# A change to a kernel

A Trainium2 kernel in Tile. Each change is traced through the code before it is run; then its result is given, and at the end why.

## The inputs

From the reference program:

~~~python
kernel_name = 'mk_gnn_ffn_d4_gnn_r8_5af5a5'
~~~

The reference program's inputs, by name, type and shape:

~~~text
x: float32 [1250, 512]
src: int32 [20000]
dst: int32 [20000]
edge_attr_4: float32 [20000, 4]
L0_gnn_W: float32 [512, 512]
L0_gnn_b: float32 [512]
L0_ffn_gate_w: float32 [8, 512]
L0_ffn_gate_b: float32 [8]
L0_ffn_w1: float32 [8, 512, 2048]
L0_ffn_b1: float32 [8, 2048]
L0_ffn_w2: float32 [8, 2048, 512]
L0_ffn_b2: float32 [8, 512]
L1_gnn_W: float32 [512, 512]
L1_gnn_W_edge: float32 [4, 512]
L1_gnn_att_src: float32 [4, 128]
L1_gnn_att_dst: float32 [4, 128]
L1_gnn_att_edge: float32 [4, 128]
L1_gnn_bias: float32 [512]
L1_gnn_gamma: float32 [512]
L1_gnn_beta: float32 [512]
L1_ffn_Wr: float32 [512, 8]
L1_ffn_br: float32 [8]
L1_ffn_W1: float32 [8, 512, 256]
L1_ffn_b1: float32 [8, 256]
L1_ffn_W2: float32 [8, 256, 512]
L1_ffn_b2: float32 [8, 512]
L2_gnn_W1: float32 [512, 1024]
L2_gnn_att_src1: float32 [4, 256]
L2_gnn_att_dst1: float32 [4, 256]
L2_gnn_b1: float32 [1024]
L2_gnn_W2: float32 [1024, 1024]
L2_gnn_att_src2: float32 [4, 256]
L2_gnn_att_dst2: float32 [4, 256]
L2_gnn_b2: float32 [1024]
L2_gnn_fcW: float32 [1024, 512]
L2_gnn_fcb: float32 [512]
L2_ffn_gfc1_w: float32 [512, 512]
L2_ffn_gfc1_b: float32 [512]
L2_ffn_gfc2_w: float32 [8, 512]
L2_ffn_gfc2_b: float32 [8]
L2_ffn_W1: float32 [256, 512]
L2_ffn_b1: float32 [256]
L2_ffn_W2: float32 [512, 256]
L2_ffn_b2: float32 [512]
L2_ffn_ln_g: float32 [512]
L2_ffn_ln_b: float32 [512]
L2_ffn_tv_W1: float32 [8, 256, 512]
L2_ffn_tv_b1: float32 [8, 256]
L2_ffn_tv_W2: float32 [8, 512, 256]
L2_ffn_tv_b2: float32 [8, 512]
L2_ffn_tv_ln_g: float32 [8, 512]
L2_ffn_tv_ln_b: float32 [8, 512]
L3_gnn_W_self: float32 [512, 512]
L3_gnn_W_neigh: float32 [512, 512]
L3_gnn_bias: float32 [512]
L3_gnn_gamma: float32 [512]
L3_gnn_beta: float32 [512]
L3_ffn_W_router: float32 [512, 32]
L3_ffn_b_router: float32 [32]
L3_ffn_W_up: float32 [8, 512, 1365]
L3_ffn_b_up: float32 [8, 1365]
L3_ffn_W_down: float32 [32, 1365, 512]
L3_ffn_b_down: float32 [32, 512]
~~~

## The kernel

This version passes the check below. Parts that the changes do not touch are left out, as marked.

~~~python
from contextlib import ExitStack
from types import SimpleNamespace
import concourse.bass as bass
import concourse.tile as tile
from concourse import mybir
from concourse._compat import with_exitstack
from concourse.masks import make_identity
F32 = mybir.dt.float32
F16 = mybir.dt.float16
BF16 = mybir.dt.bfloat16
I32 = mybir.dt.int32
U32 = mybir.dt.uint32
U16 = mybir.dt.uint16
AF = mybir.ActivationFunctionType
OP = mybir.AluOpType
AX = mybir.AxisListType
ds = bass.ds
N = 1250
E = 20000
D = 512
P = 125
NT = N // P
EJ = E // P
GS = 512
NG = 50
NM = 46
# ... lines 27 to 31 left out
class Net:
    def __init__(self, ctx, tc, a):
# ... lines 34 to 37 left out
        self.stream("wst")
# ... lines 39 to 54 left out
        self.bgrp = c.tile([1, NG], I32, name="bgrp")
        self.wa = [c.tile([128, kt, 8], F32, name=f"wa{j}") for j, kt in ((1, 4), (2, 8))]
        self.mbd = tc.dram_tile([N, N], BF16, name="mbd")
    def pool(self, ctx, name, bufs=1, side=None):
        return ctx.enter_context(self.tc.tile_pool(name=name, bufs=bufs, side=side, reuse_waits="tile"))
    def stream(self, name):
        self.wctx = ExitStack()
        self.wst = self.pool(self.wctx, name, bufs=4)
    def bank(self, name):
        return self.psum.tile([128, 512], F32, name=name, tag="b")
    def weights(self, src, p, n, name, queue=None):
        w = self.wst.tile([128, 2048], F32, name=name, tag="w")
        dst = w[:p, :n]
        if len(src.shape) == 3:
            dst = dst.rearrange("p (k n) -> p k n", k=src.shape[1])
        (queue or self.nc.sync).dma_start(dst, src)
        return dst
# ... lines 72 to 129 left out
    def l0_gnn(self, done):
        nc, tc, a, X, ES, SI = self.nc, self.tc, self.a, self.X, self.ES, self.SI
        W1 = N + 1
        with ExitStack() as ctx:
# ... lines 134 to 139 left out
            with ExitStack() as c2:
                table, rowi = self.grouped(c2)
                w = self.wst.tile([128, 2048], F32, name="g0w", tag="w").rearrange("p (k n) -> p k n", k=4)
                held = [self.wst.tile([128, 2048], F32, name="held", tag="w") for _ in range(3)]
                def records(g):
                    o = nc.sync.value_load(rowi[0:1, g:g + 1], min_val=0, max_val=E)
                    nc.sync.dma_start(ES[:, 4 * g:4 * g + 4, :].rearrange("p t r -> p (t r)"),
                                      table[ds(o, GS), :].rearrange("(p t) r -> p (t r)", p=128))
                for g in range(18):
                    records(g)
                r = self.pool(c2, "ring")
# ... lines 151 to 178 left out
                def counted(g):
# ... lines 180 to 184 left out
                    b = nc.scalar.value_load(self.bgrp[0:1, g:g + 1], min_val=0, max_val=NT - 1)
                    for i, (c0, cn) in enumerate(cols):
                        nc.scalar.copy(S[:, ds(b, 1), c0:c0 + cn], pss[i][:P, None, :cn])
# ... lines 188 to 226 left out
                ET = mybir.EngineType
                with self.rest([ET.PE, ET.DVE, ET.Activation]):
# ... lines 229 to 231 left out
            with ExitStack() as c2:
                r = self.pool(c2, "g0r", bufs=2)
                one = self.pool(c2, "g0d")
# ... lines 235 to 307 left out
    def topk(self, p, wm, ne, k, rows, name, dup=False):
# ... lines 309 to 313 left out
        with ExitStack() as c2:
            q = self.pool(c2, name + "_t")
# ... lines 316 to 329 left out
        idx = p.tile([rows, nr, ne], I32, name=name + "_idx")
# ... lines 331 to 351 left out
        nc, tc, a, X, ne = self.nc, self.tc, self.a, self.X, 8
# ... lines 353 to 374 left out
    def l0_ffn(self, route, nxt):
        nc, tc, a, X = self.nc, self.tc, self.a, self.X
        ne, cap, hid = 8, 187, 2048
        nf = hid // 128
        rows = [(0, 128), (128, cap - 128)]
        xnd, xd = self.f0.xnd, self.f0.xd
        with ExitStack() as ctx:
# ... lines 382 to 392 left out
            for t in range(NT):
                nc.vector.tensor_scalar(nv[:, t, 0:1], self.iota_p[:P, :], float(t * P), None, OP.add)
            spare = p.tile([128, 2], F32, name="f0spare")
            for r in range(2):
                nc.vector.tensor_scalar(spare[:, r:r + 1], self.iota_p, float(N + 128 * r), None, OP.add)
            with ExitStack() as c2:
                pr = self.softmax(c2, self.f0, ne, "f0r")
                q = self.pool(c2, "f0q")
# ... lines 401 to 424 left out
            gi = p.tile([128, ne, 2], I32, name="f0gi")
            si = p.tile([128, ne, 2], I32, name="f0si")
# ... lines 427 to 451 left out
            def turned(e):
                xgt[e] = q.tile([128, 4, cap], F32, name="f0xgt")
                for k in range(4):
                    ps = self.bank("f0_ps")
                    for r, (r0, rn) in enumerate(rows):
                        nc.tensor.transpose(ps[:, r0:r0 + rn], xgs[e][r][:rn, k * 128:(k + 1) * 128],
                                            self.ident[:rn, :rn])
                    self.copy(xgt[e][:, k, :], ps[:, :cap])
            def up(e, c):
                if c == 0:
                    ht[e] = q.tile([128, nf, cap], F32, name="f0ht")
                w = self.weights(a["L0_ffn_w1"][e, c], 128, 2048, "f0w1").rearrange("p (k n) -> p k n", k=4)
                for f in range(4):
                    ps = self.bank("f0_ps1")
                    for k in range(4):
                        nc.tensor.matmul(ps[:, :cap], lhsT=w[:, k, f * 128:(f + 1) * 128],
                                         rhs=xgt[e][:, k, :], start=k == 0, stop=k == 3)
                    ft = 4 * c + f
                    nc.scalar.activation(ht[e][:, ft, :], ps[:, :cap], AF.Gelu, bias=b1[:, e, ft:ft + 1])
            def down(e):
                acc[e] = [self.bank(f"f0_acc{d}") for d in range(4)]
                for c in range(4):
                    w = self.weights(a["L0_ffn_w2"][e, c], 128, 2048, "f0w2").rearrange("p (f n) -> p f n", f=4)
                    for f in range(4):
                        for d in range(4):
                            nc.tensor.matmul(acc[e][d][:, :cap], lhsT=w[:, f, d * 128:(d + 1) * 128],
                                             rhs=ht[e][:, 4 * c + f, :], start=c == 0 and f == 0, stop=c == 3 and f == 3)
# ... lines 479 to 505 left out
            turned(0)
            for e in range(ne):
                up(e, 0)
# ... lines 509 to 513 left out
                for c in range(1, 4):
                    up(e, c)
                if e + 1 < ne:
                    turned(e + 1)
                prepare(e)
                down(e)
# ... lines 520 to 532 left out
    def l1_start(self, ctx):
# ... lines 534 to 543 left out
        f.ctx = ExitStack()
# ... lines 545 to 558 left out
        def prepare(e):
            if e == 1:
                wt = self.weights(a["L1_gnn_WT"].rearrange("p h k -> p (h k)"), 128, 2048, "g1wt")
# ... lines 562 to 577 left out
                nc.vector.tensor_scalar(em[:, 0, :], ps[:, 48:52], 1.0 / E, None, OP.mult)
# ... lines 579 to 584 left out
        def later(i, xt):
            if i == 0:
                f.w = self.weights(a["L1_gnn_W"].rearrange("(k p) n -> p k n", p=128), 128, 2048, "g1w")
# ... lines 588 to 610 left out
    def l1_gnn(self, nxt):
# ... lines 612 to 616 left out
        with ExitStack() as c2:
            self.l1_edges(c2)
        self.stream("wst2")
        done = self.l1_route(nxt)
        with ExitStack() as c2:
            q = self.pool(c2, "g1f")
            q2 = self.pool(c2, "g1f2", bufs=2)
            bb = self.rowbc(q, a["L1_gnn_bias"], D, "g1b")
            gam = q.tile([128, 4], F32, name="g1gam")
            nc.gpsimd.dma_start(gam, a["L1_gnn_gamma"])
            den = q.tile([P, NT, nh], F32, name="g1den")
            nc.vector.tensor_scalar(den, ACC[:, :, :, ch], 1e-16, None, OP.add)
            nc.vector.reciprocal(den, den)
            ps = self.bank("g1_ps3")
            for h in range(nh):
                for i in range(NT):
                    nc.tensor.matmul(ps[:, h * ch:(h + 1) * ch], lhsT=den[:, i, h:h + 1].to_broadcast([P, 128]),
                                     rhs=ACC[:, i, h, 0:ch], start=i == 0, stop=i == NT - 1)
            O = self.f1.norm.xn
            for i in range(NT):
                ov = O[:, i, :].rearrange("p (h c) -> p h c", h=nh)
                if i % 3:
                    nc.vector.tensor_tensor(ov, ACC[:, i, :, 0:ch], den[:, i, :, None].to_broadcast([P, nh, ch]), OP.mult)
                else:
                    for h in range(nh):
                        nc.scalar.activation(ov[:, h], ACC[:, i, h, 0:ch], AF.Copy, scale=den[:, i, h:h + 1])
            mu = q.tile([128, D], F32, name="g1mu")
            nc.vector.scalar_tensor_tensor(mu, ps, 1.0 / N, bb, OP.mult, OP.add)
            nc.vector.tensor_tensor(mu, bb, mu, OP.subtract)
            ps = self.bank("g1_ps4")
            for i in range(NT):
                nc.vector.tensor_tensor(O[:, i, :], O[:, i, :], mu[:P, :], OP.add)
                sq = q2.tile([P, D], F32, name="g1sq")
                nc.scalar.activation(sq, O[:, i, :], AF.Square)
                nc.tensor.matmul(ps, lhsT=self.ones[:P, :], rhs=sq, start=i == 0, stop=i == NT - 1)
            row = q.tile([1, D], F32, name="g1row")
            nc.vector.tensor_copy(row, ps[0:1, :])
            ps = self.bank("g1_ps6")
            for b in range(4):
                nc.tensor.matmul(ps[:, b:b + 1], lhsT=row[:, b * 128:(b + 1) * 128], rhs=self.ones[0:1, 0:1],
                                 start=True, stop=True)
            var = q.tile([128, 4], F32, name="g1var")
            nc.vector.tensor_scalar(var, ps[:, 0:4], 1.0 / N, EPS, OP.mult, OP.add)
            rs = q.tile([128, 4], F32, name="g1rs")
            self.rsqrt(q, rs, var, "g1")
            nc.vector.tensor_tensor(rs, rs, gam, OP.mult)
            dg = q.tile([128, 4, 128], F32, name="g1dg")
            nc.vector.tensor_tensor(dg, self.ident[:, None, :].to_broadcast([128, 4, 128]),
                                    rs[:, :, None].to_broadcast([128, 4, 128]), OP.mult)
            ps = self.bank("g1_ps5")
            nc.tensor.matmul(ps, lhsT=self.ones, rhs=dg.rearrange("p b n -> p (b n)"), start=True, stop=True)
            for i in range(NT):
                nc.vector.tensor_tensor(O[:, i, :], O[:, i, :], ps[:P, :], OP.mult)
                nc.vector.tensor_tensor(X[:, i, :], X[:, i, :], O[:, i, :], OP.add)
                done(i)
    def l1_route(self, ctx):
        nc, a, X, ne = self.nc, self.a, self.X, 8
        f = self.f1 = SimpleNamespace()
        p = f.p = self.pool(ctx, "f1")
        f.xnd = self.tc.dram_tile([N, D], F32, name="f1xn")
        f.norm = Norm(self, ctx, "f1n", keep="rows", scalar=True)
        f.wr = p.tile([128, 4, ne], F32, name="f1wr")
        nc.gpsimd.dma_start(f.wr, a["L1_ffn_Wr"].rearrange("(k p) e -> p k e", p=128))
        f.br = self.rowbc(p, a["L1_ffn_br"], ne, "f1br")
        f.logits = {}
        def later(i, xt):
            if not f.logits:
                f.logits[0] = self.bank("f1_ps")
            for k in range(4):
                nc.tensor.matmul(f.logits[0][:P, i * ne:(i + 1) * ne], lhsT=xt[:, k, :],
                                 rhs=f.wr[:, k, :], start=k == 0, stop=k == 3)
        xts = {}
        def done(i):
            if not f.norm.pair(i, X):
                return
            for j in (i - 1, i):
                nc.gpsimd.dma_start(f.xnd[j * P:(j + 1) * P, :], f.norm.xn[:, j, :])
                xts[j] = f.norm.turned(j)
            for j in (i - 3, i - 2):
                if j >= 0:
                    later(j, xts.pop(j))
            if i == NT - 1:
                for j in (i - 1, i):
                    later(j, xts.pop(j))
# ... lines 701 to 712 stand in the diff
            lt = p.tile([128, 128], F32, name="f1lt")
            nc.vector.tensor_scalar(lt, self.iota[:, :128], self.iota_p, None, OP.is_gt)
            fl = p.tile([P, ne, NT], F32, name="f1fl")
            nc.vector.memset(fl, 1.0)
            nc.vector.memset(fl[:, :, 0:1], 0.0)
            lg = p.tile([P, NT, ne], F32, name="f1lg")
            nc.vector.tensor_tensor(lg, self.f1.logits[0][:P, :NT * ne].rearrange("p (t e) -> p t e", t=NT),
                                    self.f1.br[:P, None, :].to_broadcast([P, NT, ne]), OP.add)
            m8 = p.tile([P, NT, 8], F32, name="f1m8")
            i8 = p.tile([P, NT, 8], U32, name="f1i8")
            for i in range(NT):
                nc.vector.max(m8[:, i, :], lg[:, i, :])
                nc.vector.max_index(i8[:, i, :], m8[:, i, :], lg[:, i, :])
            i1 = p.tile([P, NT], F32, name="f1i1")
            nc.vector.tensor_copy(i1, i8[:, :, 0])
            mk = p.tile([P, ne, NT], F32, name="f1mk")
            nc.vector.tensor_tensor(mk, i1[:, None, :].to_broadcast([P, ne, NT]),
                                    self.iota[:P, :ne, None].to_broadcast([P, ne, NT]), OP.is_equal)
            mkf = mk.rearrange("p e t -> p (e t)")
            ps = self.bank("f1_ps0")
            nc.tensor.matmul(ps[:P, :ne * NT], lhsT=lt[:P, :P], rhs=mkf, start=True, stop=True)
            ps2 = self.bank("f1_ps1")
            nc.tensor.matmul(ps2[:P, :ne * NT], lhsT=self.ones[:P, :P], rhs=mkf, start=True, stop=True)
            tot = p.tile([P, ne, NT], F32, name="f1tot")
            nc.vector.tensor_copy(tot.rearrange("p e t -> p (e t)"), ps2[:P, :ne * NT])
            inc = p.tile([P, ne, NT], F32, name="f1inc")
            nc.vector.tensor_tensor_scan(inc.rearrange("p e t -> p (e t)"), fl.rearrange("p e t -> p (e t)"),
                                         tot.rearrange("p e t -> p (e t)"), 0.0, OP.mult, OP.add)
            n1 = p.tile([P, ne], F32, name="f1n1")
            nc.vector.tensor_scalar(n1, inc[:, :, NT - 1], 127.0, None, OP.add)
            ni = p.tile([P, ne], I32, name="f1ni")
            nc.vector.tensor_copy(ni, n1)
            gi = p.tile([P, ne], I32, name="f1gi")
            nc.vector.tensor_scalar(gi, ni, 7, None, OP.logical_shift_right)
            gn = p.tile([P, ne], F32, name="f1gn")
# ... lines 748 to 753 stand in the diff
            es = p.tile([1, ng], F32, name="f1es")
            nc.vector.tensor_reduce(es, eg, AX.X, OP.add)
            nc.vector.tensor_scalar(es, es, float(ne - 1), None, OP.min)
            ei = p.tile([1, ng], I32, name="f1ei")
            nc.vector.tensor_copy(ei, es)
            nc.vector.tensor_tensor(gend, gend, gn, OP.subtract)
            nc.vector.tensor_tensor(inc, inc, tot, OP.subtract)
            nc.vector.scalar_tensor_tensor(inc, gend[:, :, None].to_broadcast([P, ne, NT]), 128.0, inc,
                                           OP.mult, OP.add)
            nc.vector.tensor_tensor(inc.rearrange("p e t -> p (e t)"), inc.rearrange("p e t -> p (e t)"),
                                    ps[:P, :ne * NT], OP.add)
            nc.vector.tensor_tensor(inc, inc, mk, OP.mult)
            pos = p.tile([P, NT], F32, name="f1pos")
            nc.vector.tensor_reduce(pos, inc.rearrange("p e t -> p t e"), AX.X, OP.add)
            posi = p.tile([P, NT], I32, name="f1posi")
            nc.vector.tensor_copy(posi, pos)
            qi = p.tile([P, 2, NT], I32, name="f1qi")
            nc.vector.tensor_scalar(qi[:, 0], posi, 127, None, OP.bitwise_and)
            nc.vector.tensor_scalar(qi[:, 1], posi, 7, None, OP.logical_shift_right)
            qf = p.tile([P, 2, NT], F32, name="f1qf")
            nc.vector.tensor_copy(qf, qi)
            sl = p.tile([P, NT, 128], F16, name="f1sl")
            nc.vector.tensor_tensor(sl, self.iota[:P, None, :128].to_broadcast([P, NT, 128]),
                                    qf[:, 0, :, None].to_broadcast([P, NT, 128]), OP.is_equal)
            gr = p.tile([P, NT, ng], F32, name="f1gr")
            nc.vector.tensor_tensor(gr, self.iota[:P, None, :ng].to_broadcast([P, NT, ng]),
                                    qf[:, 1, :, None].to_broadcast([P, NT, ng]), OP.is_equal)
            gn16 = p.tile([P, NT, ng], F16, name="f1gn16")
            nc.vector.tensor_tensor(gn16, gr, nid[:, :, None].to_broadcast([P, NT, ng]), OP.mult)
            ps = self.bank("f1_ps5")
            for t in range(NT):
                nc.tensor.matmul(ps[:, :ng], lhsT=sl[:, t, :], rhs=gn16[:, t, :], start=t == 0, stop=t == NT - 1)
# ... lines 786 to 796 stand in the diff
                ps = self.bank("f1_ps2")
                for k in range(4):
                    nc.tensor.transpose(ps[:, k * 128:(k + 1) * 128], xg[g][:, k * 128:(k + 1) * 128], self.ident)
                xt[g] = q.tile([128, 4, 128], F32, name="f1xt")
                self.copy(xt[g].rearrange("p k n -> p (k n)"), ps)
            def up(g):
                w1 = w[g][:, :4 * hid].rearrange("p (k n) -> p k n", k=4)
                ps = self.bank("f1_ps3")
                for f in range(2):
                    for k in range(4):
                        nc.tensor.matmul(ps[:, f * 128:(f + 1) * 128], lhsT=w1[:, k, f * 128:(f + 1) * 128],
                                         rhs=xt[g][:, k, :], start=k == 0, stop=k == 3)
                h[g] = q.tile([128, 2, 128], F32, name="f1h")
                for f in range(2):
                    nc.scalar.activation(h[g][:, f, :], ps[:, f * 128:(f + 1) * 128], AF.Relu,
                                         bias=b[g][:, D + f:D + f + 1])
            def down(g):
                w2 = w[g][:, 4 * hid:4 * hid + 2 * D].rearrange("p (k n) -> p k n", k=2)
                ps = self.bank("f1_ps4")
                for f in range(2):
                    nc.tensor.matmul(ps, lhsT=h[g][:, f, :], rhs=w2[:, f, :], start=f == 0, stop=f == 1)
                y = q.tile([128, D], F32, name="f1y")
# ... lines 819 to 831 stand in the diff
            for i in range(NT):
                o = q2.tile([P, D], F32, name="f1og")
                self.gather(o, ys, posi[:, i:i + 1])
                nc.vector.tensor_tensor(X[:, i, :], X[:, i, :], o, OP.add)
                done(i)
    def row_to_dram(self, pool, dst, src, n, name):
        row = pool.tile([8, N], F32, name=name, tag="row")[:n, :]
        for c0, cn in CHUNKS:
            ps = self.bank(name + "_ps")
            for i in range(cn // P):
                self.nc.tensor.transpose(ps[:n, i * P:(i + 1) * P], src[:, c0 // P + i, :], self.ident[:P, :P])
            self.copy(row[:, c0:c0 + cn], ps[:n, :cn])
        self.nc.gpsimd.dma_start(dst, row)
    def gat(self, HT, H, kt, wa, W, bias, name):
        nc, tc = self.nc, self.tc
        nh = 4
        thirds = [(0, 417), (417, 417), (834, 416)]
        asd = tc.dram_tile([2 * nh, N], F32, name=name + "_as")
        qd = tc.dram_tile([2 * nh, N], F32, name=name + "_qd")
        dd = tc.dram_tile([2 * nh, N], F32, name=name + "_dd")
        with ExitStack() as ctx:
            p = self.pool(ctx, name)
            bc = p.tile([128, 2 * nh], F32, name=name + "_b")
            nc.gpsimd.dma_start(bc, bias)
            AC = p.tile([P, NT, 2 * nh], F32, name=name + "_ac")
            A8 = p.tile([P, NT, nh], F32, name=name + "_a8")
            A2 = p.tile([P, NT, nh], F32, name=name + "_a2")
            Q = p.tile([P, NT, nh, 2], F32, name=name + "_q")
            mx = p.tile([P, NT, nh], F32, name=name + "_mx")
            tiny = p.tile([128, 1], F32, name=name + "_tiny")
            nc.vector.memset(tiny, 1e-16)
            rows = self.wst.tile([128, 2048], F32, name=name + "_rows", tag="w")[:2 * nh, :N]
            qm = self.pool(ctx, name + "m", bufs=3)
            qt = self.pool(ctx, name + "t", bufs=7)
            def wide(rows, what):
                return qt.tile([rows, N], F32, name=name + what, tag="t")
            pss = [self.bank(f"{name}_ps{c}") for c in range(3)]
            for k in range(kt):
                for c, (c0, cn) in enumerate(thirds):
                    nc.tensor.matmul(pss[c][:2 * nh, :cn], lhsT=wa[:, k, :], rhs=HT[:, k, c0:c0 + cn],
                                     start=k == 0, stop=k == kt - 1)
            for c, (c0, cn) in enumerate(thirds):
                nc.scalar.copy(rows[:, c0:c0 + cn], pss[c][:2 * nh, :cn])
            nc.sync.dma_start(asd, rows)
            asb = []
            for h in range(nh):
                t = wide(128, "_asb")
                nc.sync.dma_start(t, asd[h:h + 1, :].to_broadcast([128, N]))
                asb.append(t[:P, :])
            ps = self.bank(name + "_ps4")
            for i in range(NT):
                nc.tensor.transpose(ps[:P, i * 8:i * 8 + 8], rows[:, i * P:(i + 1) * P], self.ident[:8, :8])
            nc.vector.tensor_copy(AC, ps[:P, :NT * 8].rearrange("p (t e) -> p t e", t=NT))
            nc.vector.tensor_scalar(A8, AC[:, :, 0:nh], 0.8, None, OP.mult)
            nc.vector.tensor_scalar(A2, AC[:, :, 0:nh], 0.2, None, OP.mult)
            ws = [[self.weights(W[hf, g], 128, 2048, name + "w").rearrange("p (k n) -> p k n", k=4)
                   for g in range(kt // 4)] for hf in range(2)]
            def maxima(h0, tiles=range(NT)):
                if h0 not in junks:
                    junks[h0] = wide(P, "_junk")
                junk = junks[h0]
                for i in tiles:
                    mb = qm.tile([P, N], BF16, name=name + "_mb")
                    nc.gpsimd.dma_start(mb, self.mbd[i * P:(i + 1) * P, :])
                    for h in (h0, h0 + 1):
                        nc.vector.tensor_tensor_reduce(junk, mb, asb[h], 1.0, -3e38, OP.add, OP.max,
                                                       accum_out=mx[:, i, h:h + 1])
                if tiles[-1] < NT - 1:
                    return
                m, d, q = mx[:, :, h0:h0 + 2], AC[:, :, nh + h0:nh + h0 + 2], Q[:, :, h0:h0 + 2, :]
                nc.vector.tensor_tensor(m, m, d, OP.add)
                nc.vector.scalar_tensor_tensor(m, m, 0.2, m, OP.mult, OP.max)
                nc.vector.tensor_tensor(q[:, :, :, 0], d, m, OP.subtract)
                nc.vector.scalar_tensor_tensor(q[:, :, :, 1], d, 0.2, m, OP.mult, OP.subtract)
            junks = {}
            def turned(h0):
                q = Q[:, :, h0:h0 + 2, :]
                qr = wide(4, "_qr")
                for c0, cn in CHUNKS:
                    ps = self.bank(name + "_ps5")
                    for i in range(cn // P):
                        nc.tensor.transpose(ps[:4, i * P:(i + 1) * P],
                                            q[:, c0 // P + i].rearrange("p h j -> p (h j)"), self.ident[:P, :P])
                    nc.scalar.copy(qr[:, c0:c0 + cn], ps[:4, :cn])
                nc.sync.dma_start(qd[2 * h0:2 * h0 + 4, :], qr)
# ... lines 917 to 924 left out
            def terms(h):
                qb[h] = []
                for j in range(2):
                    t = self.wst.tile([128, 2048], F32, name=name + "_qb", tag="w")[:, :N]
# ... lines 929 to 933 left out
            turned(0)
# ... lines 935 to 1017 left out
            for n, (h, s) in enumerate(steps):
                if late and n < 5:
                    maxima(2, range(2 * n, 2 * n + 2))
                if n == 5:
                    turned(2)
# ... lines 1023 to 1037 left out
    def l2_norm(self, ctx):
# ... lines 1039 to 1042 left out
        f.ctx = ExitStack()
        nm = Norm(self, f.ctx, "g2n", side="right", scalar=True)
        def done(i):
            if nm.pair(i, X):
                for j in (i - 1, i):
                    nm.turned(j, f.HT[:, 0:4, j * P:(j + 1) * P])
        return done
    def l2_gnn(self, ctx, nxt):
        nc, a, X, HT = self.nc, self.a, self.X, self.g2.HT
        self.g2.ctx.close()
        with ctx:
            with ExitStack() as c2:
                q = self.pool(c2, "g2h")
# ... lines 1056 to 1059 left out
            with ExitStack() as c2:
                q = self.pool(c2, "g2f", side="right")
# ... lines 1062 to 1065 left out
                ws = [self.weights(fw[c], 128, 2048, "g2fw") for c in range(2)]
# ... lines 1067 to 1081 left out
    def l2_start(self, ctx):
        nc, a, ne = self.nc, self.a, 8
# ... lines 1084 to 1102 left out
        for r, nm in ((0, "b"), (32, "g")):
            base = self.rowbc(p, a["L2_ffn_ln_" + nm], D, "f2ln" + nm)
            nc.gpsimd.dma_start(tv[r:r + 8, :], a["L2_ffn_tv_ln_" + nm])
            f.ln[nm] = base, tv, r
    def merged_norm(self, nm):
        nc = self.nc
        base, tv, r = self.f2.ln[nm]
# ... lines 1110 to 1115 left out
    def l2_ffn(self, start):
        nc, a, X, f2 = self.nc, self.a, self.X, self.f2
        ne, hid = 8, 256
        gb1, g2w, g2b, g2c, b1, tb1, tb2, p = f2.gb1, f2.g2w, f2.g2b, f2.g2c, f2.b1, f2.tb1, f2.tb2, f2.p
        XN, XNT = f2.norm.xn, f2.norm.xnt
        with ExitStack() as ctx:
            for i in range(NT):
                f2.norm.turned(i)
            w = self.weights(a["L2_ffn_gfc1_w"].rearrange("(k p) n -> p k n", p=128), 128, 2048, "f2gw")
# ... lines 1125 to 1152 left out
            c2 = ExitStack()
            t2 = self.pool(c2, "f2t", bufs=4, side="right")
            for nm, kt in (("W1", 4), ("W2", 2)):
                m[nm] = p.tile([128, 4 * hid], F32, name="f2m" + nm).rearrange("p (k n) -> p k n", k=kt)
                nc.sync.dma_start(m[nm], a["L2_ffn_" + nm].rearrange("(k p) n -> p k n", p=128))
                tv = a["L2_ffn_tv_" + nm].rearrange("e (k p) n -> e p k n", p=128)
                for e in range(0, ne, 2):
                    t = (self.wst if nm == "W1" else t2).tile([128, 2, kt, 4 * hid // kt], F32, name="f2tv", tag="w")
                    for j in range(2):
                        nc.sync.dma_start(t[:, j], tv[e + j])
                        tvs[nm, e + j] = t[:, j]
            def merged(nm, c0, c1):
                o = m[nm][:, :, c0:c1]
                for e in range(ne):
                    nc.vector.scalar_tensor_tensor(o, tvs[nm, e][:, :, c0:c1], g[:, e:e + 1], o, OP.mult, OP.add)
            h = p.tile([128, 2, N], F32, name="f2h")
            def up(f):
                for c0, cn in CHUNKS:
                    ps = self.bank("f2_ps4")
                    for k in range(4):
                        nc.tensor.matmul(ps[:, :cn], lhsT=m["W1"][:, k, f * 128:(f + 1) * 128],
                                         rhs=XNT[:, k, c0:c0 + cn], start=k == 0, stop=k == 3)
                    nc.scalar.activation(h[:, f, c0:c0 + cn], ps[:, :cn], AF.Relu, bias=b1[:, f:f + 1])
# ... lines 1176 to 1178 left out
            up(0)
            merged("W1", 128, 256)
            up(1)
# ... lines 1182 to 1188 left out
            c2.close()
            done = start()
            nm = Norm(self, ctx, "f2l", bufs=2)
            for i in range(NT):
# ... lines 1193 to 1198 left out
                self.add_normed(nm, i, XN[:, i, :], lng)
                done(i)
    def add_normed(self, nm, i, h, gamma):
        nc, X = self.nc, self.X
        o = nm.tile(i, h, o=h)
        nc.vector.tensor_tensor(o, o, gamma[:P, :], OP.mult)
        nc.vector.tensor_tensor(X[:, i, :], X[:, i, :], o, OP.add)
    def l3_start(self, ctx):
# ... lines 1207 to 1210 left out
        wn = self.weights(a["L3_gnn_W_neigh"].rearrange("(k p) n -> p k n", p=128), 128, 2048, "g3wn")
        ws = self.weights(a["L3_gnn_W_self"].rearrange("(k p) n -> p k n", p=128), 128, 2048, "g3ws")
# ... lines 1213 to 1235 left out
    def l3_gnn(self, done):
        nc, X, f = self.nc, self.X, self.g3
        with ExitStack() as ctx:
            q = self.pool(ctx, "g3q", bufs=2)
            nm = Norm(self, ctx, "g3l", bufs=2)
            for i in range(NT):
# ... lines 1242 to 1248 left out
                self.add_normed(nm, i, h, f.gam)
                done(i)
    def l3_route(self, ctx, out):
        nc, tc, a, X, ne = self.nc, self.tc, self.a, self.X, 32
# ... lines 1253 to 1273 left out
    def l3_ffn(self, out, route):
        nc, tc, a, X = self.nc, self.tc, self.a, self.X
        ne, gs, k, ff = 32, 4, 39, 1365
# ... lines 1277 to 1280 left out
        with ExitStack() as ctx:
# ... lines 1282 to 1285 left out
            with ExitStack() as c2:
                pr = self.softmax(c2, self.f3, ne, "f3r")
# ... lines 1288 to 1290 left out
            ng = ne // gs
# ... lines 1292 to 1306 left out
            def up(g, c):
                if c == 0:
                    ht[g] = q.tile([128, nf, gs * k], F32, name="f3ht")
                    nc.gpsimd.memset(ht[g][64:96, nf - 1, :], 1.0)
                f0 = 4 * c
                cn = min(512, ff - f0 * 128)
                w = self.weights(a["L3_ffn_W_up"][g, :, 4 * f0 * 128:4 * (f0 * 128 + cn)], 128, 4 * cn, "f3wu")
                w = w.rearrange("p (k n) -> p k n", k=4)
                for f in range(f0, min(f0 + 4, nf)):
                    ps = self.bank("f3_ps1")
                    o = (f - f0) * 128
                    for i in range(4):
                        nc.tensor.matmul(ps[:fr[f], :gs * k], lhsT=w[:, i, o:o + fr[f]], rhs=xgt[g][:, i, :],
                                         start=i == 0, stop=i == 3)
                    nc.scalar.activation(ht[g][:fr[f], f, :], ps[:fr[f], :gs * k], AF.Silu,
                                         bias=bu[:fr[f], g, f:f + 1])
            def down(g, ph):
                j0 = ph // 2 * 2
                f0, f1 = halves[ph % 2]
                if ph % 2 == 0:
                    acc[g, j0] = self.bank("f3_ps2")
                ps = acc[g, j0]
                ws = []
                for j in range(j0, j0 + 2):
                    e = g * gs + j
                    w = wdp.tile([128, 6, D], F32, name="f3wd")
                    full = min(f1, nf - 1) - f0
                    nc.sync.dma_start(w[:, :full, :].rearrange("p f n -> p (f n)"),
                                      a["L3_ffn_W_down"][e, :, f0 * D:(f0 + full) * D])
                    if f1 == nf:
                        nc.sync.dma_start(w[:96, full, :], a["L3_ffn_W_down_last"][e])
                    ws.append(w)
                for f in range(f0, f1):
                    n = 128 if f < nf - 1 else 96
                    for h in range(2):
                        j = j0 + h
                        nc.tensor.matmul(ps[64 * h:64 * h + k, :], lhsT=ht[g][:n, f, j * k:(j + 1) * k],
                                         rhs=ws[h][:n, f - f0, :], start=f == 0, stop=f == nf - 1)
                if ph % 2:
                    for h in range(2):
                        e = g * gs + j0 + h
                        y = q.tile([k, D], F32, name=f"f3y{h}")
                        nc.vector.tensor_scalar(y, ps[64 * h:64 * h + k, :], sel[64 * h:64 * h + k, 0, e:e + 1], None,
                                                OP.mult)
                        self.scatter_add(out, idx[:k, 0, e:e + 1], y)
            gathered(0)
            for c in range(3):
                up(0, c)
            gathered(1)
            for g in range(ng):
                for ph in range(4):
                    down(g, ph)
                    if ph < 3 and g + 1 < ng:
                        up(g + 1, ph)
                    if ph == 1 and g + 2 < ng:
                        gathered(g + 2)
    def edge_bits(self):
# ... lines 1364 to 1369 left out
        with ExitStack() as c3:
            r = self.pool(c3, "g1b")
            d0 = r.tile([128, ST], F32, name="g1d0")
            nc.vector.tensor_scalar(d0, ES[:, :, 1], float(2 ** nb - 1), None, OP.min)
            x = r.tile([128, ST], I32, name="g1x0")
            nc.vector.tensor_copy(x, d0)
            xp = r.tile([128, 1], I32, name="g1xp0")
# ... lines 1377 to 1379 left out
            nc.vector.memset(T[:, :, 2 * nb:nr], -float(nb) * C)
# ... lines 1381 to 1386 left out
            xs = [x, r.tile([128, ST], I32, name="g1x1")]
            for b in range(nb):
# ... lines 1389 to 1392 left out
                yp = r.tile([128, 1], I32, name=f"g1yp{b}")
# ... lines 1394 to 1405 left out
    def l1_edges(self, ctx):
# ... lines 1407 to 1420 left out
        def gathers(g, after=False):
            G = gq.tile([128, 4, tw], F32, name="G")
            ix, o = SI, 4 * g
            if after:
                ix, o = q8.tile([128, 4], I32, name="ix"), 0
# ... lines 1426 to 1452 left out
        def turned(g):
            for k in range(4):
                nc.tensor.transpose(tr[:P, k * 128:(k + 1) * 128], st[g]["oh"][:, k, :], self.ident)
            ohT = st[g]["ohT"] = q4.tile([P, GS], F32, name="ohT")
            nc.scalar.copy(ohT, tr[:P, :])
# ... lines 1458 to 1461 left out
        def maxima(g):
# ... lines 1463 to 1468 left out
            b = v["b"] = nc.vector.value_load(self.bgrp[0:1, g:g + 1], min_val=0, max_val=NT - 1)
            M = AM[:, ds(b, 1), nh:]
            nc.vector.tensor_tensor(gm, gm, AM[:, ds(b, 1), 0:nh], OP.add)
# ... lines 1472 to 1475 left out
            nc.vector.tensor_copy(mn, AM[:, ds(b, 1), :])
# ... lines 1477 to 1480 left out
        def fetched(g):
            for k in range(4):
                nc.tensor.matmul(mg[:, g % 2 * 4 + k, :], lhsT=st[g]["ohT"][:, k * 128:(k + 1) * 128],
                                 rhs=st[g]["mn"][:, 0, :], start=True, stop=True)
# ... lines 1485 to 1510 left out
        def added(g):
            b, co = st.pop(g)["b"], pr[g // 2]["co"][:, g % 2, :]
            for h in range(nh):
                dst = ACC[:, ds(b, 1), h, :]
# ... lines 1515 to 1524 left out
        E = mybir.EngineType
        with self.tc.manual_schedule(engines={E.DVE, E.Activation, E.PE}):
            for j in range(2):
                gathers(j)
            for i in range(-2, NP + 1):
# ... lines 1530 to 1542 left out
                one(turned, i + 1, 0)
# ... lines 1544 to 1559 left out
                one(turned, i + 1, 1)
                at(coded, i + 2)
                for j in range(2):
                    one(fetched, i + 1, j)
# ... lines 1564 to 1568 left out
        with self.rest([E.PE, E.DVE, E.Activation, E.Pool]):
            for i in range(NP, NG // 2):
# ... lines 1571 to 1575 left out
                for g in (2 * i, 2 * i + 1):
                    turned(g)
                    spread(g)
                    maxima(g)
                for g in (2 * i, 2 * i + 1):
                    fetched(g)
# ... lines 1582 to 1587 left out
    def rest(self, engines):
        E = mybir.EngineType
        flag = self.nc.values_load(self.more[0:1, 0:1], engines=engines, min_val=0, max_val=NG - NM)
        return self.tc.If(flag != 0)
    def edges(self, ctx):
        p = self.pool(ctx, "edges", side="right")
        self.ES = p.tile([128, ST, REC], F32, name="ES")
        self.SI = p.tile([128, ST], I32, name="SI")
        self.first = p.tile([128, NG], F32, name="first")
        self.more = p.tile([1, 1], I32, name="more")
        self.easum = p.tile([80, 4], F32, name="easum")
    def l2_scores(self, p):
        nc, a = self.nc, self.a
        n = 0
        for c, kt in enumerate((4, 8)):
# ... lines 1603 to 1607 left out
            for b0 in range(0, 8, nb):
                w = self.weights(a[f"L2_gnn_WT{c + 1}"][b0 // nb], 128, 2048, "wa_w").rearrange("p (b k) -> p b k", b=nb)
# ... lines 1610 to 1621 left out
    def slots(self, p, wm, cap, name, between):
        nc = self.nc
        ne, nj = 8, 16
        S1 = p.tile([P, NT, ne], F32, name=name + "_s1")
        with ExitStack() as c2:
            c2.enter_context(self.tc.manual_schedule(engines={mybir.EngineType.PE}))
            q = self.pool(c2, name + "s")
            pi = q.tile([128, 1], I32, name=name + "_pi")
            nc.vector.tensor_copy(pi, self.iota_p)
            j = q.tile([128, 1], I32, name=name + "_j")
            nc.vector.tensor_scalar(j, pi, nj - 1, None, OP.bitwise_and)
            ei = q.tile([128, 1], I32, name=name + "_ei")
# ... lines 1634 to 1637 left out
            nc.vector.tensor_scalar(lo, ef, float(nj), None, OP.mult)
# ... lines 1639 to 1641 left out
            nc.vector.tensor_scalar(same, dif, float(nj), None, OP.is_lt)
            nc.vector.scalar_tensor_tensor(same, dif, 0.0, same, OP.is_ge, OP.mult)
            base = q.tile([128, 1], I32, name=name + "_base")
            nc.vector.memset(base, 0)
            V = q.tile([128, N], F32, name=name + "_v")
            wr = q.tile([P, NT, ne, nj], F32, name=name + "_wr")
            nc.vector.tensor_copy(wr, wm[:, :, :, None].to_broadcast([P, NT, ne, nj]))
            for c0, cn in CHUNKS:
                ps = self.bank(name + "_ps")
                for i in range(cn // P):
                    nc.tensor.transpose(ps[:, i * P:(i + 1) * P], wr[:, c0 // P + i].rearrange("p e j -> p (e j)"),
# ... lines 1653 to 1655 left out
            T = q.tile([128, 1], I32, name=name + "_t")
            cnt = q.tile([128, 1], F32, name=name + "_cnt")
            ge = q.tile([128, 1], F32, name=name + "_ge")
            top = q.tile([128, 1], I32, name=name + "_top")
            for sh in (26, 22, 18, 14, 10, 6, 2, 0):
# ... lines 1661 to 1664 left out
                nc.vector.tensor_scalar(ge, cnt, float(cap), 1.0 if sh else 0.25, OP.is_ge, OP.mult)
# ... lines 1666 to 1673 left out
            nc.vector.tensor_scalar(n1, n1, -1.0, float(cap), OP.mult, OP.add)
# ... lines 1675 to 1692 left out
    def grouped(self, ctx):
        nc, tc, a = self.nc, self.tc, self.a
        EP, EQ = 80, E // 80
        table = tc.dram_tile([E + GS, REC], F32, name="table")
        p = self.pool(ctx, "ord")
        di = p.tile([EP, EQ + 1], I32, name="di")
        si = p.tile([EP, EQ], I32, name="si")
# ... lines 1700 to 1709 left out
        nc.sync.dma_start(table[E:, :].rearrange("(p t) r -> p t r", p=128), none)
# ... lines 1711 to 1717 left out
        nc.scalar.dma_start(table[:E, :].rearrange("(p j) r -> p (j r)", p=EP), rec.rearrange("p j r -> p (j r)"))
# ... lines 1719 to 1722 left out
        for b in range(1, NT):
            nc.vector.tensor_scalar(ge, df[:, :EQ], float(P * b), None, OP.is_ge, OP.add, accum_out=cn[:, b - 1:b])
        ps = self.bank("ord_ps")
        nc.tensor.matmul(ps[:, :NT], lhsT=self.ones[:EP, :], rhs=cn, start=True, stop=True)
        wrong = p.tile([1, 1], I32, name="wrong")
        nc.vector.tensor_copy(wrong, ps[0:1, NT - 1:NT])
        G = p.tile([128, NT + 1], F32, name="G")
        nc.vector.memset(G[:, 0:1], float(E))
# ... lines 1731 to 1734 left out
        ngi = p.tile([128, NT], I32, name="ngi")
        nc.vector.tensor_scalar(ngi, cnt, float(GS - 1), float(GS), OP.add, OP.max)
        nc.vector.tensor_scalar(ngi, ngi, 9, None, OP.logical_shift_right)
        ng = p.tile([128, NT], F32, name="ng")
        nc.vector.tensor_copy(ng, ngi)
        start = p.tile([128, NT], F32, name="start")
        nc.vector.tensor_tensor_scan(start, self.ones[:, :NT], ng, 0.0, OP.mult, OP.add)
        nc.vector.tensor_tensor(start, start, ng, OP.subtract)
        nc.vector.tensor_tensor(self.more, start[0:1, NT - 1:], ng[0:1, NT - 1:], OP.add)
        nc.vector.tensor_scalar(self.more, self.more, NM, -NM, OP.max, OP.add)
        off = p.tile([128, NT], F32, name="off")
        nc.vector.tensor_scalar(off, G[:, :NT], -1.0, float(E), OP.mult, OP.add)
        w = p.tile([128, NT], F32, name="w")
        nc.vector.scalar_tensor_tensor(w, start, -float(GS), off, OP.mult, OP.add)
# ... lines 1749 to 1759 left out
        nc.vector.scalar_tensor_tensor(row, self.iota[:, :NG], float(GS), row, OP.mult, OP.add)
        rowi = p.tile([1, NG], I32, name="rowi")
        nc.vector.tensor_scalar(rowi, row[0:1, :], float(E), None, OP.min)
# ... lines 1763 to 1767 left out
        nc.vector.tensor_scalar(first, gb, -1.0, float(P), OP.add, OP.mult)
        ET = mybir.EngineType
        flag = nc.values_load(wrong[0:1, 0:1], engines=[ET.Pool, ET.DVE, ET.PE], min_val=0, max_val=E)
        with tc.If(flag != 0):
            with ExitStack() as c2:
                q = self.pool(c2, "rank")
# ... lines 1774 to 1780 left out
                for b in range(NT):
                    nc.vector.tensor_scalar(oh, df[:, :EQ], float(P * b), None, OP.is_ge)
                    nc.vector.scalar_tensor_tensor(oh, df[:, :EQ], float(P * (b + 1)), oh, OP.is_lt, OP.mult)
# ... lines 1784 to 1787 left out
                add = q.tile([EP, NT], F32, name="add")
# ... lines 1789 to 1792 left out
                for b in range(NT):
                    nc.vector.tensor_scalar(oh, df[:, :EQ], float(P * b), None, OP.is_ge)
                    nc.vector.scalar_tensor_tensor(oh, df[:, :EQ], float(P * (b + 1)), oh, OP.is_lt, OP.mult)
                    nc.vector.scalar_tensor_tensor(oh, sc[:, b, :], add[:, b:b + 1], oh, OP.add, OP.mult)
                    nc.vector.tensor_tensor(pos, pos, oh, OP.add)
                posi = q.tile([EP, EQ], I32, name="posi")
# ... lines 1799 to 1806 left out
class Norm:
# ... lines 1808 to 1849 left out
    def tile(self, i, x, vector=False, o=None):
        self.stats(i, x)
        self.scales(i, i + 1)
        return self.out(i, x, vector, o)
# ... lines 1854 to 1860 left out
    def lagged(self, i, later):
        if i > 0:
            self.turns[i - 1] = self.turned(i - 1)
        if i > 1:
            later(i - 2, self.turns.pop(i - 2))
        if i == NT - 1:
            self.turns[i] = self.turned(i)
            for j in (i - 1, i):
                later(j, self.turns.pop(j))
    def turned(self, i, t=None):
        o, nc = self.outs.pop(i), self.n.nc
        ps = self.n.bank(self.name + "_ps")
        for k in range(4):
            nc.tensor.transpose(ps[:, k * P:(k + 1) * P], o[:, k * 128:(k + 1) * 128], self.n.ident[:P, :P])
        if t is not None:
            pass
        elif self.xnt is not None:
            t = self.xnt[:, :, i * P:(i + 1) * P]
        else:
            t = self.q.tile([128, 4, P], F32, name=self.name + "_t")
        (nc.scalar.copy if self.scalar else self.n.copy)(t, ps[:, :4 * P].rearrange("p (k n) -> p k n", k=4))
        return t
@with_exitstack
def tile_gnn(ctx: ExitStack, tc: tile.TileContext, a, out: bass.AP):
    n = Net(ctx, tc, a)
    f1, g2, f2, g3 = ExitStack(), ExitStack(), ExitStack(), ExitStack()
    with ExitStack() as c2:
        n.edges(c2)
        route = ExitStack()
        n.l0_gnn(n.l0_start(route))
        n.l0_ffn(route, c2)
# ... lines 1892 to 1897 left out
    route = ExitStack()
# ... lines 1899 to 1920 left out
def _layout_l1f(i):
# ... lines 1922 to 1924 left out
    i["L1_ffn_w"] = np.concatenate([
# ... lines 1926 to 1987 left out
~~~

## The check

Each version is built for the chip and then run in the instruction-level simulator with its race detector on. The run must end, and the outputs must be finite and agree with the reference within bounds. A version can fail by a data race, a semaphore race, a deadlock, NaN or inf, wrong values, a read of memory that it has not written, or a refusal by the build. The simulator fills memory that was never written with NaN and refuses most reads of bytes that still belong to an earlier tile. Tile gives a tile its slot at its first write; tiles of one tag take their slots in the order in which the code first writes them, while other ready work may be reordered; a deadlock over slots is found when the kernel is built.

## Change 1, to the kernel above

~~~diff
--- before.py
+++ after.py
@@ -701,12 +701,16 @@
         return done
     def l1_ffn(self, done):
         nc, tc, a, X = self.nc, self.tc, self.a, self.X
-        ne, hid, ng = 8, 256, 17
+        ne, hid, ng, nm = 8, 256, 17, 13
         ys = tc.dram_tile([ng * 128, D], F32, name="f1ys")
         with ExitStack() as ctx:
             p, xnd = self.f1.p, self.f1.xnd
             q = self.pool(ctx, "f1q", bufs=2)
             w4 = self.pool(ctx, "f1w", bufs=4)
+            z = p.tile([128, D], F32, name="f1z")
+            nc.vector.memset(z, 0.0)
+            for g in range(nm, ng):
+                nc.gpsimd.dma_start(ys[g * 128:(g + 1) * 128, :], z)
             nid = p.tile([P, NT], F32, name="f1nid")
             for t in range(NT):
                 nc.vector.tensor_scalar(nid[:, t:t + 1], self.iota_p[:P, :], float(t * P), None, OP.add)
@@ -748,6 +752,8 @@
             nc.vector.tensor_copy(gn, gi)
             gend = p.tile([P, ne], F32, name="f1gend")
             nc.vector.tensor_tensor_scan(gend, self.ones[:P, :ne], gn, 0.0, OP.mult, OP.add)
+            more = p.tile([1, 1], I32, name="f1more")
+            nc.vector.tensor_scalar(more, gend[0:1, ne - 1:], float(nm), -float(nm), OP.max, OP.add)
             eg = p.tile([1, ng, ne], F32, name="f1eg")
             nc.vector.tensor_tensor(eg, self.iota[0:1, :ng, None].to_broadcast([1, ng, ne]),
                                     gend[0:1, None, :].to_broadcast([1, ng, ne]), OP.is_ge)
@@ -786,11 +792,12 @@
             node = p.tile([128, ng], I32, name="f1node")
             nc.vector.tensor_copy(node, ps[:, :ng])
             xg, xt, w, b, h = {}, {}, {}, {}, {}
-            def fetched(g):
+            def fetched(g, w4, wst):
                 xg[g] = w4.tile([128, D], F32, name="f1xg")
                 self.gather(xg[g], xnd, node[:, g:g + 1])
                 r = nc.sync.value_load(ei[0:1, g:g + 1], min_val=0, max_val=ne - 1)
-                w[g] = self.weights(a["L1_ffn_w"][ds(r, 1), :, :].rearrange("o p n -> (o p) n"), 128, 4 * hid + 2 * D, "f1w")
+                w[g] = wst.tile([128, 2048], F32, name="f1w", tag="w")[:, :4 * hid + 2 * D]
+                nc.sync.dma_start(w[g], a["L1_ffn_w"][ds(r, 1), :, :].rearrange("o p n -> (o p) n"))
                 b[g] = w4.tile([128, D + 2], F32, name="f1b")
                 nc.sync.dma_start(b[g], a["L1_ffn_b"][ds(r, 1), :, :].rearrange("o p n -> (o p) n"))
             def turned(g):
@@ -819,13 +826,23 @@
                 nc.vector.tensor_tensor(y, ps, b[g][:, :D], OP.add)
                 nc.scalar.dma_start(ys[g * 128:(g + 1) * 128, :], y)
             for g in range(2):
-                fetched(g)
+                fetched(g, w4, self.wst)
+            E = mybir.EngineType
+            flag = nc.values_load(more[0:1, 0:1], engines=[E.PE, E.DVE, E.Activation, E.Pool, E.SP], min_val=0,
+                                  max_val=ng - nm)
+            with tc.If(flag != 0), ExitStack() as c2:
+                wr = self.pool(c2, "f1r")
+                for g in range(nm, ng):
+                    fetched(g, wr, wr)
+                    turned(g)
+                    up(g)
+                    down(g)
             turned(0)
-            for g in range(ng):
-                if g + 2 < ng:
-                    fetched(g + 2)
+            for g in range(nm):
+                if g + 2 < nm:
+                    fetched(g + 2, w4, self.wst)
                 up(g)
-                if g + 1 < ng:
+                if g + 1 < nm:
                     turned(g + 1)
                 down(g)
             q2 = self.pool(ctx, "f1o", bufs=4)
~~~

### Trace

1. The diff in order.
 - New constant `nm = 13`.
 - New tile `f1z` [128, 512] F32 in `p`, memset to zero, then four gpsimd DMAs into `ys` rows 1664 to 2175.
 - New I32 [1, 1] tile `f1more`, from `gend[0:1, ne - 1:]`.
 - `fetched` takes its pools as arguments and spells out the weight DMA.
 - After `fetched(0)` and `fetched(1)` comes a flag load on five engines and a `tc.If` holding groups 13 to 16. A one-buffer pool `f1r` serves it.
 - The main loop runs to 13 in place of 17.

2. The zero fill. `nc.vector.memset(z, 0.0)` writes all 512 columns of all 128 partitions before the DMAs read them. For g = 13 the rows are 1664:1792, and for g = 16 they are 2048:2176. `ys` has 17·128 = 2176 rows, so the last slice ends exactly at the tensor. Source and destination are both [128, 512] F32, so there is no cast. Every row of `ys` is now written whichever way the branch goes: 0 to 1663 by the main loop, the rest by `z`.

3. Can the zeros land after the real rows? Inside the branch `nc.scalar.dma_start(ys[g * 128:(g + 1) * 128, :], y)` writes the same bytes from another queue, and the Trainium skill's page on DMA bandwidth and descriptors says that queues give no order between DMAs; only a completion wait does. `ys` is a `tc.dram_tile`, so the write after write is a tracked dependency, and Tile puts the wait on the second writer. The final `self.gather(o, ys, posi[:, i:i + 1])` is a reader of the same tile and depends on both writers. That closes the pair.

4. The flag's value. `gend` is the inclusive scan of `gn` over eight experts, so column 7 holds the total number of groups. `more` is read from it before `nc.vector.tensor_tensor(gend, gend, gn, OP.subtract)` turns it into starts. Total 10 gives max(10, 13) − 13 = 0; total 13 gives 0; total 14 gives 1; total 17 gives 4. Could a total exceed 17? Each expert's count is rounded up to 128, so the total is at most (1250 + 8·127)/128 = 17.7, hence 17. The declared range 0 to `ng - nm` = 4 holds. The write from F32 to I32 follows the form of `self.more` in `grouped`, and these are small whole numbers.

5. Do skipped groups matter? If the total is at most 13, `posi` is below 13·128 = 1664, so no gathered row belongs to groups 13 to 16. If the total is 14, the flag is nonzero and all four run. Groups past the total have `es` clipped to `ne - 1` and nodes that came from zero sums, so node 0 is gathered; finite data goes to rows that nothing uses.

6. Names and shapes in `fetched`. The width is 4·256 + 2·512 = 2048, so `[:, :2048]` is the whole tile, and the DMA has the same 2-D source as before. For the main loop `wst` is `self.wst` with tag "w", the same four slots that `weights` used. For the branch it is `wr`. `E = mybir.EngineType` makes `E` local to `l1_ffn`; does an earlier line of that function read the edge count? None of its lines before the assignment uses `E`, so there is no unbound name. `b`, `h`, `xt`, `xg`, `w` are dictionaries keyed by g, and 13 to 16 do not collide with the live keys 0 and 1.

7. Slots around the branch. Before it, `fetched(0)` and `fetched(1)` fill two of four `w4` slots for each tag and two of four "w" slots. The branch takes none of those; it takes `f1xg`, "w" and `f1b` from `wr`. Trip 13 fills the three single slots, then `turned`, `up` and `down` read them; trip 14 refills after those readers finish. Its last readers are the second-layer matmuls and the add of `b[g][:, :D]`, all earlier in code than the refill, so no cycle arises. `f1xt`, `f1h` and `f1y` take two slots each from `q`: 13 and 14 first, 15 reuses 13's, 16 reuses 14's. After the branch, group 0 reuses the slot of 15. No tile in `q` is held open across the branch, since the first `turned(0)` comes after it.

8. Main loop. `turned(0)`; at g = 0 comes `fetched(2)`, `up(0)`, `turned(1)`, `down(0)`. At g = 6: `fetched(8)`, `up(6)`, `turned(7)`, `down(6)`. At g = 10, `fetched(12)` is the last fetch; at g = 12 only `up` and `down` run. At most three groups are fetched ahead against four slots, so it drains.

9. Engines in the branch. Transposes and matmuls are on PE; the bias add is on DVE; Relu and the output DMA are on Activation; the weight DMAs and `value_load` are on sync, that is SP; the gather and `self.copy` have unseen bodies. The list names PE, DVE, Activation, Pool and SP, so every engine that could carry an instruction has the flag. The PSUM tiles come from tag "b" in code order, each evacuated inside the branch before group 0 asks for banks; Tile serializes two engines on one bank.

10. Space. `f1r` holds 8192 + 2048 + 2056 bytes per partition, about 12 KiB, and closes before `f1o` opens with 4·2048 = 8 KiB. `f1z` adds 2 KiB. The peak grows by about 6 KiB; the other pools alive here are partly left out, so the total cannot be formed.

11. Weighing. No printed line gives an unordered pair, an unwritten read or a slot cycle. The riskiest new access is the branch's write to `ys` over the zero fill; it closes by `ys` being one tracked `dram_tile`. The remaining doubts are SBUF space and the handling of DMAs inside the branch. The forecast is a pass.

Verdict before the run: it passes the check (chance of passing: 80 in 100).

### Result

The version passed the check. It also gave the right result on a Trainium2 chip.

## Why change 1 passed

A near version deadlocked:

~~~text
DeadlockException: Deadlock detected!
Tile f1xg_12133 (needed by I-12132, BassTileConditionalBlock from kernel.py::828) is waiting for a slot of tag 'f1xg' (without tag= or offset=, a tile's tag is its name) of pool 'f1w' (bufs=4); only 2 of that tag's slots are held (by f1xg_12084, f1xg_12101), but this control-flow block can't start until as many are free as its body uses.
If the tiles on a line above must be live at the same time, raise bufs= for their tag or give some of them another tag.
  line 1995, in kernel: with _tile.TileContext(nc) as tc:
~~~

From that version to this one:

~~~diff
--- before.py
+++ after.py
@@ -708,4 +708,8 @@
             q = self.pool(ctx, "f1q", bufs=2)
             w4 = self.pool(ctx, "f1w", bufs=4)
+            z = p.tile([128, D], F32, name="f1z")
+            nc.vector.memset(z, 0.0)
+            for g in range(nm, ng):
+                nc.gpsimd.dma_start(ys[g * 128:(g + 1) * 128, :], z)
             nid = p.tile([P, NT], F32, name="f1nid")
             for t in range(NT):
@@ -789,9 +793,10 @@
             nc.vector.tensor_copy(node, ps[:, :ng])
             xg, xt, w, b, h = {}, {}, {}, {}, {}
-            def fetched(g):
+            def fetched(g, w4, wst):
                 xg[g] = w4.tile([128, D], F32, name="f1xg")
                 self.gather(xg[g], xnd, node[:, g:g + 1])
                 r = nc.sync.value_load(ei[0:1, g:g + 1], min_val=0, max_val=ne - 1)
-                w[g] = self.weights(a["L1_ffn_w"][ds(r, 1), :, :].rearrange("o p n -> (o p) n"), 128, 4 * hid + 2 * D, "f1w")
+                w[g] = wst.tile([128, 2048], F32, name="f1w", tag="w")[:, :4 * hid + 2 * D]
+                nc.sync.dma_start(w[g], a["L1_ffn_w"][ds(r, 1), :, :].rearrange("o p n -> (o p) n"))
                 b[g] = w4.tile([128, D + 2], F32, name="f1b")
                 nc.sync.dma_start(b[g], a["L1_ffn_b"][ds(r, 1), :, :].rearrange("o p n -> (o p) n"))
@@ -822,11 +827,12 @@
                 nc.scalar.dma_start(ys[g * 128:(g + 1) * 128, :], y)
             for g in range(2):
-                fetched(g)
+                fetched(g, w4, self.wst)
             E = mybir.EngineType
             flag = nc.values_load(more[0:1, 0:1], engines=[E.PE, E.DVE, E.Activation, E.Pool, E.SP], min_val=0,
                                   max_val=ng - nm)
-            with tc.If(flag != 0):
+            with tc.If(flag != 0), ExitStack() as c2:
+                wr = self.pool(c2, "f1r")
                 for g in range(nm, ng):
-                    fetched(g)
+                    fetched(g, wr, wr)
                     turned(g)
                     up(g)
@@ -835,5 +841,5 @@
             for g in range(nm):
                 if g + 2 < nm:
-                    fetched(g + 2)
+                    fetched(g + 2, w4, self.wst)
                 up(g)
                 if g + 1 < nm:
~~~

Most easily broken: the slots that `tc.If(flag != 0)` needs while `fetched(0)` and `fetched(1)` are already live.

The near version called `fetched(g)` in the block, on pool `f1w`. Groups 13 to 16 make four `f1xg` tiles, as many as `bufs=4`. The message says the block "can't start until as many are free as its body uses", and that f1xg_12084 and f1xg_12101 hold two. Likely these are the tiles of groups 0 and 1: their readers `turned(0)` and `turned(1)` come after the block, so the block waits for slots that only later code frees. The build found it, so no program reached a chip. The rule comes from the message alone.

Here `wr = self.pool(c2, "f1r")` and `fetched(g, wr, wr)` give the block its own `f1xg`, "w" and `f1b`, with no earlier holder. One buffer suffices because each trip's readers (`turned`, `up`, `down`) precede the next trip's write. Pool `q` is also used inside, but the printed lines show no tile of it live across the block: `turned(0)` follows it. The same held "w" and `f1b` slots would have blocked the near version too, but its message names only `f1xg`; that is not run.

The zero fill of `ys` also differs; what its absence would do is not run.

The trace in hindsight. Step 7 decided it: the branch takes none of the slots that groups 0 and 1 hold, and no `q` tile is open across it. It did not state that the block, as the message puts it, "can't start until as many are free as its body uses", so it cleared the right place without that rule. Step 11 named the write to `ys` as the riskiest access; the near version's message points to slots instead.

Recounted: 2266/128 = 17.7, rows 1664 to 2175, and 12296 bytes for `f1r`.

Steps 9 and 10 rested on left-out lines: the bodies of `gather` and `copy`, and the other pools' space. The pass settles the space doubt and shows that the build accepts the DMAs inside the branch; whether the inputs took the branch is not shown. The chip run gave the right result as well.

To carry over. When a group of loop trips moves into a `tc.If` block, count for each tag the tiles its body makes, up to `bufs`, against the slots still held by tiles whose readers come after the block; a separate pool for the block removes that conflict.
